# A change to a kernel

A Trainium2 kernel in Tile for eight cores. Each change is traced through the code before it is run; then its result is given, and at the end why.

## The inputs

From the reference program:

~~~python
kernel_name = 'mk_sandwich_d1_jaxref_r4_68d77b'
~~~

The reference program's inputs, by name, type and shape, before any split over the cores:

~~~text
L0_attn_x: bfloat16 [2, 4096, 256]
L0_attn_W_in: bfloat16 [256, 1024]
L0_attn_conv_w: bfloat16 [512, 1, 4]
L0_attn_conv_b: bfloat16 [512]
L0_attn_W_xproj: bfloat16 [512, 48]
L0_attn_W_dt: bfloat16 [16, 512]
L0_attn_b_dt: bfloat16 [512]
L0_attn_A_log: bfloat16 [512, 16]
L0_attn_D_skip: bfloat16 [512]
L0_attn_W_out: bfloat16 [512, 256]
L0_ffn_router: bfloat16 [256, 8]
L0_ffn_experts_gate: bfloat16 [8, 256, 128]
L0_ffn_experts_up: bfloat16 [8, 256, 128]
L0_ffn_experts_down: bfloat16 [8, 128, 256]
L0_ffn_shared_gate: bfloat16 [256, 256]
L0_ffn_shared_up: bfloat16 [256, 256]
L0_ffn_shared_down: bfloat16 [256, 256]
~~~

## The kernel

This version passes the check below. Lines that stand in the diff are not repeated here, as marked.

~~~python
import numpy as np
import concourse.bass as bass
import concourse.tile as tile
from concourse import mybir
from concourse.masks import make_identity
from concourse.expressions import smax
from contextlib import ExitStack
BF = mybir.dt.bfloat16
F32 = mybir.dt.float32
ALU = mybir.AluOpType
AF = mybir.ActivationFunctionType
NCH = 4
CH = 1024
# ... lines 14 to 20 stand in the diff
        "L0_attn_W_dt": (None, q),
        "L0_attn_b_dt": (q,),
        "L0_attn_A_log": (q, None),
        "L0_attn_D_skip": (q,),
    }
def kernel(tc, ins, outs):
    nc = tc.nc
# ... lines 28 to 67 stand in the diff
            return t16, t32
        cb16, cb32 = load_vec("cb", 4)
        S.dma_start(out=cb16[:], in_=ins["L0_attn_conv_b"].rearrange("(j p) -> p j", p=128))
# ... lines 71 to 94 stand in the diff
                                in_=ins[en][:, k * 128:(k + 1) * 128, :].rearrange("e p f -> p e f"))
# ... lines 96 to 123 stand in the diff
            rs = work.tile([128, n, 1], F32, name=name + "rs", tag="lnrs", bufs=4)
            for i, a in enumerate(src_list):
                V.bn_stats(st[:npart, i, :], a)
                V.bn_aggr(mv[:npart, i, :], st[:npart, i, :])
            if act:
                S.activation(rs[:npart], mv[:npart, :, 1:2], AF.Ln, bias=epst[:npart, 0:1])
                S.activation(rs[:npart], rs[:npart], AF.Exp, scale=-0.5)
            else:
                V.tensor_scalar(mv[:npart, :, 1:2], mv[:npart, :, 1:2], EPS, None, ALU.add)
                G.tensor_tensor(rs[:npart], mv[:npart, :, 1:2], mhalf[:npart, 0:n].unsqueeze(2), ALU.pow)
            if mask is not None:
                V.tensor_tensor(rs[:npart, 0, :], rs[:npart, 0, :], mask, ALU.mult)
            if not nbias:
                return mv, rs
            nb = work.tile([128, n, 1], F32, name=name + "nb", tag="lnnb", bufs=4)
            V.scalar_tensor_tensor(nb[:npart], mv[:npart, :, 0:1], -1.0, rs[:npart], ALU.mult, ALU.mult)
            return nb, rs
        def ln_apply(eng, dst, src, mv, rs, i, npart=128):
            if eng is V:
                eng.tensor_scalar(dst, src, mv[:npart, i, 0:1], rs[:npart, i, 0:1], ALU.subtract, ALU.mult)
            elif eng is S:
# ... lines 145 to 169 stand in the diff
            yield
            tp = psg.tile([128, 2, 2, 128], BF, name="tp", tag="g")
# ... lines 172 to 219 stand in the diff
                sl = slice(hf * 512, hf * 512 + 512)
                dp = psg.tile([128, 512], F32, name="dp", tag="g")
                T.matmul(dp[:], Wdt[:], dts[:, sl], start=True, stop=True)
                if hf == 0:
# ... lines 224 to 277 stand in the diff
            op = psg.tile([128, 2, 256], F32, name="op", tag="g")
            for b in range(2):
                for q in range(4):
                    T.matmul(op[:, b, :], yg_r[c][:, b * 4 + q, :], Wout[:, q, :], start=(q == 0), stop=(q == 3))
            nb, rs = ln_stats([op[:, b, :] for b in range(2)], 2, "l2", act=True, nbias=True)
            yield
            x1 = work.tile([128, 2, 256], F32, name="x1")
            for b in range(2):
                ln_apply(S, x1[:, b, :], op[:, b, :], nb, rs, b)
            G.tensor_tensor(x1[:], x1[:], xt[c][:], ALU.add)
            yield
            nb, rs = ln_stats([x1[:, b, :] for b in range(2)], 2, "l3", act=True, nbias=True)
            xn = work.tile([128, 2, 256], BF, name="xn2", bufs=1)
            for b in range(2):
                ln_apply(G, xn[:, b, :], x1[:, b, :], nb, rs, b)
            yield
            tp = psg.tile([128, 2, 2, 128], BF, name="tp2", tag="g")
            for k in range(2):
                for b in range(2):
                    T.transpose(tp[:, k, b, :], xn[:, b, k * 128:(k + 1) * 128], ident[:])
            xT = work.tile([128, 2, 2, 128], BF, name="xT", bufs=1)
            S.copy(xT[:], tp[:])
            lg = psg.tile([128, 2, 8], F32, name="lg", tag="g")
            for b in range(2):
                for k in range(2):
                    T.matmul(lg[:, b, :], xT[:, k, b, :], Wr[:, k, :], start=(k == 0), stop=(k == 1))
            m8 = work.tile([128, 2, 8], F32, name="m8")
            nm = work.tile([128, 2], F32, name="nm")
            for b in range(2):
                V.max(m8[:, b, :], lg[:, b, :])
            V.tensor_scalar(nm[:].unsqueeze(2), m8[:, :, 0:1], -1.0, None, ALU.mult)
            yield
            ex = work.tile([128, 2, 8], F32, name="ex")
            sm = work.tile([128, 2], F32, name="sm")
            rc = work.tile([128, 2], F32, name="rc")
            co = work.tile([128, 2, 8], F32, name="co")
            for b in range(2):
                S.activation(ex[:, b, :], lg[:, b, :], AF.Exp, bias=nm[:, b:b + 1], accum_out=sm[:, b:b + 1])
            V.reciprocal(rc[:], sm[:])
            for b in range(2):
                V.scalar_tensor_tensor(co[:, b, :], lg[:, b, :], m8[:, b, 1:2], ex[:, b, :], ALU.is_ge, ALU.mult)
                V.tensor_scalar(co[:, b, :], co[:, b, :], rc[:, b:b + 1], None, ALU.mult)
            yield
            sg = []
            for b in range(2):
                sgb = work.tile([128, 1280], BF, name="sg")
                sg.append(sgb)
                for (f0, fn) in FG:
                    gp = psg.tile([128, 512], F32, name="gp", tag="g")
# ... lines 327 to 336 stand in the diff
                    for k in range(2):
                        T.matmul(up[:, 0:fn], xT[:, k, b, :], Wgu[:, 1, k, f0:f0 + fn], start=(k == 0), stop=(k == 1))
                    e0, en = f0 // 128, fn // 128
                    if f0 == 1024:
                        V.tensor_tensor(h[:, 8:10, :].rearrange("p e f -> p (e f)"), sg[b][:, 1024:1280], up[:, 0:256], ALU.mult)
                    elif tail or f0 == 0:
                        for e in range(4):
                            V.scalar_tensor_tensor(h[:, e0 + e, :], sg[b][:, f0 + e * 128:f0 + (e + 1) * 128],
                                                   co[:, b, e0 + e:e0 + e + 1], up[:, e * 128:(e + 1) * 128], ALU.mult, ALU.mult)
                    else:
                        for e in range(4):
                            S.activation(uc[:, e0 + e, :], up[:, e * 128:(e + 1) * 128], AF.Copy,
# ... lines 349 to 449 stand in the diff
            next(pt)
        S.preload_act_table_set("silu_and_others")
        run(pt)
~~~

## The check

Each version is built for the chip and then run in the instruction-level simulator with its race detector on. The run must end, and the outputs must be finite and agree with the reference within bounds. A version can fail by a data race, a semaphore race, a deadlock, NaN or inf, wrong values, a read of memory that it has not written, or a refusal by the build. The simulator fills memory that was never written with NaN and refuses most reads of bytes that still belong to an earlier tile. Tile gives a tile its slot at its first write; tiles of one tag take their slots in the order in which the code first writes them, while other ready work may be reordered; a deadlock over slots is found when the kernel is built. The race detector takes semaphore waits and drains, with what follows from them, as order. Queue order serves between TensorE's matmuls and transposes, except in the row-tile case below; on another engine it does not order a compute instruction's write after an earlier compute instruction's read, whatever the distance. It also counts as data races, when nothing orders them, two engines on one PSUM bank and 32-partition quadrant, reads included; two matmuls from different row tiles of one tiling mode into one bank and quadrant; and two Pool instructions in which different Q7 cores both read or both write the same 16 partitions, the cores being counted from each operand's start partition. A wait on an engine's compute instruction covers its earlier compute instructions. Most reads of SBUF or PSUM bytes last written under another tensor's name are refused, padding included.

## Change 1, to the kernel above

~~~diff
--- before.py
+++ after.py
@@ -14,7 +14,8 @@
 TT = 128
 EPS = 1e-5
 LA = 5
-DAB = 7
+DAB = 8
+ENG = mybir.EngineType
 def input_shard_spec():
     q = ("core_b", "hbm")
     return {
@@ -28,40 +29,48 @@
     V, G, S, T, Y = nc.vector, nc.gpsimd, nc.scalar, nc.tensor, nc.sync
     out = outs[0]
     x = ins["L0_attn_x"]
-    mask_np = np.ones((8, 24, 1), np.float32)
-    mask_np[0, 0:6] = 0.0
+    mask_np = np.ones((8, 48, 1), np.float32)
+    mask_np[0, [0, 1, 2, 24, 25, 26]] = 0.0
     mask_tab = nc.inline_tensor(mask_np, name="halo_mask")
-    xd = [nc.dram_tensor(f"xd{c}", [96, 8, TT], BF) for c in range(NCH)]
+    xd = [nc.dram_tensor(f"xd{c}", [96, 2, 8, 64], BF) for c in range(NCH)]
+    db = nc.dram_tensor("db", [128, 8, 1024], BF)
     od = [nc.dram_tensor(f"od{c}", [8, 128, 512], BF) for c in range(NCH)]
     with ExitStack() as es:
         es.enter_context(nc.allow_non_contiguous_dma(reason="small parameter vectors"))
         es.enter_context(nc.allow_low_precision(reason="bf16 activations"))
-        es.enter_context(tc.manual_schedule(engines={mybir.EngineType.Activation}))
+        es.enter_context(tc.manual_schedule(engines={ENG.Activation, ENG.PE, ENG.DVE, ENG.Pool}))
         const = es.enter_context(tc.sbuf_pool(name="const", bufs=1))
         work = es.enter_context(tc.sbuf_pool(name="work", bufs=2))
         big = es.enter_context(tc.sbuf_pool(name="big", bufs=2))
         psy = es.enter_context(tc.psum_pool(name="psy", bufs=1))
-        psg = es.enter_context(tc.psum_pool(name="psg", bufs=6))
+        psg = es.enter_context(tc.psum_pool(name="psg", bufs=2))
+        psd = es.enter_context(tc.psum_pool(name="psd", bufs=2))
         S.preload_act_table_set("silu_and_others")
         pid = nc.sync.partition_id()
-        uz_r = [const.tile([128, 8, 256], BF, name=f"uzr{c}") for c in range(NCH)]
+        uz2 = [const.tile([128, 8, 256], BF, name=f"uzr{c}") for c in range(2)]
+        dg2 = [const.tile([128, 8, 1024], BF, name=f"dgr{c}") for c in range(2)]
+        uz_r = [uz2[c % 2] for c in range(NCH)]
+        dg_r = [dg2[c % 2] for c in range(NCH)]
         yg_r = [const.tile([128, 8, TT], BF, name=f"ygr{c}") for c in range(NCH)]
         xt = [const.tile([128, 2, 256], BF, name=f"xt{c}") for c in range(NCH)]
-        xh = const.tile([24, 256], BF, name="xh")
-        hmask = const.tile([24, 1], F32, name="hmask")
+        xh = const.tile([48, 256], BF, name="xh")
+        hmask = const.tile([48, 1], F32, name="hmask")
+        xv = x.rearrange("b (c g t) d -> c g t b d", c=NCH, g=2)
         def load_x(c):
-            Y.dma_start(out=xt[c][:], in_=x[:, bass.ds(pid * TT + c * CH, TT), :].rearrange("b t d -> t b d"))
+            for g in range(2):
+                Y.dma_start(out=xt[c][g * 64:(g + 1) * 64], in_=xv[c, g, bass.ds(pid * 64, 64)])
         load_x(0)
-        for c in range(NCH):
-            off = pid * TT + (c * CH - 3)
-            if c == 0:
-                off = smax(off, 0)
-            Y.dma_start(out=xh[c * 6:c * 6 + 6, :], in_=x[:, bass.ds(off, 3), :])
+        for b in range(2):
+            Y.dma_start(out=xh[b * 24:b * 24 + 3, :], in_=x[b, bass.ds(smax(pid * 64 - 3, 0), 3), :])
+            Y.dma_start(out=xh[b * 24 + 3:b * 24 + 24, :],
+                        in_=x[b, 509:509 + 7 * 512, :].rearrange("(k t) d -> k t d", t=512)[:, bass.ds(pid * 64, 3), :])
         Y.dma_start(out=hmask[:], in_=mask_tab[bass.ds(pid, 1), :, :].rearrange("o p f -> (o p) f"))
-        W_in_sb = const.tile([128, 2, 1024], BF, name="W_in_sb")
-        S.dma_start(out=W_in_sb[:], in_=ins["L0_attn_W_in"].rearrange("(k p) c -> p k c", p=128))
+        W_in_sb = work.tile([128, 2, 512], BF, name="W_in_sb", tag="dA", bufs=DAB)
+        S.dma_start(out=W_in_sb[:], in_=ins["L0_attn_W_in"][:, 0:512].rearrange("(k p) c -> p k c", p=128))
         cw = work.tile([128, 512, 4], BF, name="cw", tag="dA", bufs=DAB)
         S.dma_start(out=cw[:], in_=ins["L0_attn_conv_w"].rearrange("c o k -> (o c k)").partition_broadcast(128))
+        Wz = const.tile([128, 2, 512], BF, name="Wz")
+        S.dma_start(out=Wz[:], in_=ins["L0_attn_W_in"][:, 512:1024].rearrange("(k p) c -> p k c", p=128))
         def load_vec(name, n):
             t16 = const.tile([128, n], BF, name=name + "16")
             t32 = const.tile([128, n], F32, name=name + "32")
@@ -71,24 +80,33 @@
         Wx = const.tile([128, 4, 48], BF, name="Wx")
         S.dma_start(out=Wx[:], in_=ins["L0_attn_W_xproj"].rearrange("(j p) r -> p j r", p=128))
         Wdt = const.tile([48, 128], BF, name="Wdt")
-        V.memset(Wdt[:], 0.0)
-        S.dma_start(out=Wdt[0:16, :], in_=ins["L0_attn_W_dt"][:, :])
-        S.dma_start(out=Wdt[32:48, :], in_=ins["L0_attn_W_dt"][:, :])
         bd16, bd32 = load_vec("bd", 1)
-        S.dma_start(out=bd16[:], in_=ins["L0_attn_b_dt"].rearrange("(p o) -> p o", o=1))
         al16 = const.tile([128, 16], BF, name="al16")
-        S.dma_start(out=al16[:], in_=ins["L0_attn_A_log"][:, :])
         ds16, ds32 = load_vec("ds", 1)
-        S.dma_start(out=ds16[:], in_=ins["L0_attn_D_skip"].rearrange("(p o) -> p o", o=1))
-        for c in range(1, NCH):
-            load_x(c)
         Wout = const.tile([128, 4, 256], BF, name="Wout")
         Wr = const.tile([128, 2, 8], BF, name="Wr")
         Wgu = const.tile([128, 2, 2, 1280], BF, name="Wgu")
         Wd = const.tile([128, 10, 256], BF, name="Wd")
+        zt = work.tile([128, 1024], BF, name="zt", tag="dA", bufs=DAB)
+        ident = const.tile([128, 128], BF, name="ident")
+        make_identity(nc, ident[:])
+        V.memset(zt[:], 0.0)
+        V.memset(Wdt[:], 0.0)
+        Y.dma_start(out=db[:], in_=zt[:].unsqueeze(1).to_broadcast([128, 8, 1024]))
+        load_x(1)
+        Y.dma_start(out=Wdt[0:16, :], in_=ins["L0_attn_W_dt"][:, :])
+        Y.dma_start(out=Wdt[32:48, :], in_=ins["L0_attn_W_dt"][:, :])
+        Y.dma_start(out=bd16[:], in_=ins["L0_attn_b_dt"].rearrange("(p o) -> p o", o=1))
+        Y.dma_start(out=al16[:], in_=ins["L0_attn_A_log"][:, :])
+        Y.dma_start(out=ds16[:], in_=ins["L0_attn_D_skip"].rearrange("(p o) -> p o", o=1))
+        warm = psd.tile([128, 2, 512], F32, name="dbu")
+        for i in range(14):
+            T.matmul(warm[:, i % 2, :], ident[:], zt[:, 0:512], start=True, stop=True)
         def load_late():
             Y.dma_start(out=Wout[:], in_=ins["L0_attn_W_out"].rearrange("(j p) m -> p j m", p=128))
             Y.dma_start(out=Wr[:], in_=ins["L0_ffn_router"].rearrange("(k p) e -> p k e", p=128))
+            for c in range(2, NCH):
+                load_x(c)
             for w, (en, sn) in enumerate((("L0_ffn_experts_gate", "L0_ffn_shared_gate"), ("L0_ffn_experts_up", "L0_ffn_shared_up"))):
                 for k in range(2):
                     Y.dma_start(out=Wgu[:, w, k, 0:1024].rearrange("p (e f) -> p e f", e=8),
@@ -96,28 +114,26 @@
                 Y.dma_start(out=Wgu[:, w, :, 1024:1280], in_=ins[sn].rearrange("(k p) f -> p k f", p=128))
             Y.dma_start(out=Wd[:, 0:8, :], in_=ins["L0_ffn_experts_down"].rearrange("e p h -> p e h"))
             Y.dma_start(out=Wd[:, 8:10, :], in_=ins["L0_ffn_shared_down"].rearrange("(k p) h -> p k h", p=128))
-        ident = const.tile([128, 128], BF, name="ident")
-        make_identity(nc, ident[:])
         epst = const.tile([128, 1], F32, name="epst")
         V.memset(epst[:], EPS)
         mhalf = const.tile([128, 2], F32, name="mhalf")
         V.memset(mhalf[:], -0.5)
         W4 = const.tile([128, 4, 2, 512], BF, name="W4")
-        for kt in range(4):
-            for k in range(2):
-                eng = G if kt == 1 else V
-                eng.tensor_tensor(W4[:, kt, k, :], W_in_sb[:, k, 0:512], cw[:, :, kt], ALU.mult)
-        V.tensor_copy(cb32[:], cb16[:])
         Wx96 = const.tile([128, 4, 96], BF, name="Wx96")
         V.memset(Wx96[:], 0.0)
-        V.tensor_copy(Wx96[:, :, 0:32], Wx[:, :, 16:48])
-        V.tensor_copy(Wx96[:, :, 32:48], Wx[:, :, 0:16])
-        V.tensor_copy(Wx96[:, :, 64:80], Wx[:, :, 0:16])
-        V.tensor_copy(bd32[:], bd16[:])
-        V.tensor_copy(ds32[:], ds16[:])
         Aneg = const.tile([128, 16], F32, name="Aneg")
         Ddiag = const.tile([128, 128], BF, name="Ddiag")
-        V.tensor_scalar(Ddiag[:], ident[:], ds32[:, 0:1], None, ALU.mult)
+        def w4(eng, i):
+            eng.tensor_tensor(W4[:, i // 2, i % 2, :], W_in_sb[:, i % 2, 0:512], cw[:, :, i // 2], ALU.mult)
+        def small_consts():
+            V.tensor_copy(cb32[:], cb16[:])
+            V.tensor_copy(Wx96[:, :, 0:16], Wx[:, :, 32:48])
+            V.tensor_copy(Wx96[:, :, 32:48], Wx[:, :, 0:16])
+            V.tensor_copy(Wx96[:, :, 64:80], Wx[:, :, 0:16])
+        def small_consts2():
+            V.tensor_copy(bd32[:], bd16[:])
+            V.tensor_copy(ds32[:], ds16[:])
+            V.tensor_scalar(Ddiag[:], ident[:], ds32[:, 0:1], None, ALU.mult)
         def ln_stats(src_list, n, name, npart=128, mask=None, act=False, nbias=False):
             st = work.tile([128, n, 6], F32, name=name + "st", tag="lnst", bufs=4)
             mv = work.tile([128, n, 2], F32, name=name + "mv", tag="lnmv", bufs=4)
@@ -145,25 +161,31 @@
                 eng.activation(dst, src, AF.Identity, scale=rs[:npart, i, 0:1], bias=mv[:npart, i, 0:1])
             else:
                 eng.tensor_scalar(dst, src, rs[:npart, i, 0:1], mv[:npart, i, 0:1], ALU.mult, ALU.add)
-        haloT = const.tile([128, 2, 24], BF, name="haloT")
+        haloT = const.tile([128, 2, 48], BF, name="haloT")
         def halo():
-            mvh, rsh = ln_stats([xh[:, :]], 1, "h", npart=24, mask=hmask[:, 0:1])
-            xnh = const.tile([24, 256], BF, name="xnh")
-            ln_apply(V, xnh[:], xh[:], mvh, rsh, 0, npart=24)
-            hps = psg.tile([128, 2, 24], BF, name="hps", tag="g")
+            mvh, rsh = ln_stats([xh[:, :]], 1, "h", npart=48, mask=hmask[:, 0:1])
+            w4(V, 4)
+            xnh = const.tile([48, 256], BF, name="xnh")
+            ln_apply(V, xnh[:], xh[:], mvh, rsh, 0, npart=48)
+            hps = psg.tile([128, 2, 48], BF, name="hps", tag="g")
             for k in range(2):
-                T.transpose(hps[:, k, :], xnh[:, k * 128:(k + 1) * 128], ident[0:24, 0:24])
+                T.transpose(hps[:, k, :], xnh[:, k * 128:(k + 1) * 128], ident[0:48, 0:48])
             V.tensor_copy(haloT[:], hps[:])
         cc = es.enter_context(tc.collective(
             replica_groups=[list(range(8))],
-            shared_outs=[t[:] for t in uz_r] + [t[:] for t in yg_r] + [t[:] for t in xd] + [t[:] for t in od],
-            sems=4 * NCH))
-        def send(c, i, dst, src, acq, **kw):
-            inc = cc.remote_dma_broadcast_einops(dst, src, remote_sem=cc.sems[4 * c + i], **kw)
-            cc.wait_inc(cc.sems[4 * c + i], inc, acquire=[acq])
+            shared_outs=[t[:] for t in uz2] + [t[:] for t in dg2] + [t[:] for t in yg_r] + [t[:] for t in xd] + [t[:] for t in od],
+            sems=5 * NCH))
+        def send(c, i, dst, src, **kw):
+            return c, i, dst, cc.remote_dma_broadcast_einops(dst, src, remote_sem=cc.sems[5 * c + i], **kw)
+        def recv(tok, **kw):
+            c, i, dst, inc = tok
+            cc.wait_inc(cc.sems[5 * c + i], inc, acquire=[dst], **kw)
         def front(c):
             early = c == 0
             mv, rs = ln_stats([xt[c][:, b, :] for b in range(2)], 2, "l1", nbias=not early)
+            if early:
+                w4(V, 2)
+                w4(V, 3)
             xn = work.tile([128, 2, 256], BF, name="xn")
             for b in range(2):
                 ln_apply(V if early else G, xn[:, b, :], xt[c][:, b, :], mv, rs, b)
@@ -172,48 +194,81 @@
             for k in range(2):
                 for b in range(2):
                     T.transpose(tp[:, k, b, :], xn[:, b, k * 128:(k + 1) * 128], ident[:])
-            xnT = work.tile([128, 2, 2, 131], BF, name="xnT")
-            V.tensor_copy(xnT[:, :, :, 0:3], haloT[:, :, c * 6:c * 6 + 6].rearrange("p k (b i) -> p k b i", b=2))
-            S.copy(xnT[:, :, :, 3:131], tp[:])
+            xnT = work.tile([128, 2, 2, 2, 67], BF, name="xnT")
+            if early:
+                halo()
+                for i in range(5, 8):
+                    w4(V, i)
+                small_consts()
+            V.tensor_copy(xnT[:].rearrange("p k b g t -> p (k b) g t")[:, :, :, 0:3],
+                          haloT[:].rearrange("p k (b c g i) -> p (k b) c g i", b=2, c=NCH, g=2)[:, :, c])
+            S.copy(xnT[:].rearrange("p k b g t -> p (k b g) t")[:, :, 3:67],
+                   tp[:].rearrange("p k b (g t) -> p (k b g) t", g=2))
             yield
             us = work.tile([128, 8, 2, 128], BF, name="us")
             usv = us[:].rearrange("p (b j) w t -> p j w b t", b=2)
             for w in range(2):
                 for jj in range(2):
-                    ps = psg.tile([128, 2, 2, 128], F32, name="fps", tag="g")
+                    if c > 1:
+                        ps = psg.tile([128, 2, 2, 128], F32, name="fps", tag="g")
+                    elif jj == 0:
+                        pst = psd.tile([128, 4, 2, 128], F32, name="fps2", tag="dbu")
+                        ps = pst[:, 0:2]
+                    else:
+                        ps = pst[:, 2:4]
                     for j2 in range(2):
                         j = jj * 2 + j2
                         if w == 0:
                             for n in range(8):
                                 T.matmul(ps[:, j2], W4[:, n // 2, n % 2, j * 128:(j + 1) * 128],
-                                         xnT[:, n % 2, :, n // 2:n // 2 + 128], start=(n == 0), stop=(n == 7))
+                                         xnT[:, n % 2].rearrange("p b g t -> p (b g) t")[:, :, n // 2:n // 2 + 64],
+                                         start=(n == 0), stop=(n == 7))
                         else:
                             for k in range(2):
-                                T.matmul(ps[:, j2], W_in_sb[:, k, 512 + j * 128:512 + (j + 1) * 128],
-                                         xnT[:, k, :, 3:131], start=(k == 0), stop=(k == 1))
-                    if w == 0:
-                        for j2 in range(2):
-                            j = jj * 2 + j2
+                                T.matmul(ps[:, j2], Wz[:, k, j * 128:(j + 1) * 128],
+                                         xnT[:, k].rearrange("p b g t -> p (b g) t")[:, :, 3:67], start=(k == 0), stop=(k == 1))
+                    for j2 in range(2):
+                        j = jj * 2 + j2
+                        if w == 0:
                             S.activation(usv[:, j, w], ps[:, j2], AF.Silu, bias=cb32[:, j:j + 1])
-                    else:
-                        for j2 in range(2):
-                            S.activation(usv[:, jj * 2 + j2, w], ps[:, j2], AF.Silu)
-                if w == 0:
-                    xp = psg.tile([96, 2, 128], F32, name="xp", tag="g")
-                    for j in range(4):
-                        T.matmul(xp[:], Wx96[:, j, :], usv[:, j, 0], start=(j == 0), stop=(j == 3))
+                        else:
+                            S.activation(usv[:, j, w], ps[:, j2], AF.Silu)
+                    if c > 1:
+                        yield
+            if c > 1:
                 yield
-            xs = work.tile([96, 2, 4, 128], BF, name="xs")
+            xp = psg.tile([96, 2, 128], F32, name="xp", tag="g")
+            for j in range(4):
+                T.matmul(xp[:], Wx96[:, j, :], usv[:, j, 0], start=(j == 0), stop=(j == 3))
+            pb = psg.tile([128, 2, 16], F32, name="pb", tag="g")
+            for b in range(2):
+                for j in range(4):
+                    T.matmul(pb[:, b, :], us[:, b * 4 + j, 0, :], Wx[:, j, 16:32], start=(j == 0), stop=(j == 3))
+            bs = work.tile([128, 2, 16], BF, name="bs")
+            S.copy(bs[:], pb[:])
+            for b in range(2):
+                for g in range(2):
+                    Y.dma_start(out=bass.AP(db, g * 64 * 8192 + b * 4096, [[8192 + 16, 64], [1024, 4], [1, 16]]),
+                                in_=bs[g * 64:g * 64 + 64, b].unsqueeze(1).to_broadcast([64, 4, 16]))
+            xs = work.tile([96, 2, 4, 128], BF, name="xs", bufs=1)
             for b in range(2):
                 S.copy(xs[0:64, b], xp[0:64, b].unsqueeze(1).to_broadcast([64, 4, 128]))
                 V.tensor_tensor(xs[64:96, b], xp[64:96, b].unsqueeze(1).to_broadcast([32, 4, 128]),
                                 xs[32:64, b], ALU.subtract)
-            send(c, 0, xd[c][:], xs[:].rearrange("p b q t -> p (b q) t"), xd[c][:], rearrange="R p S t -> S p R t")
-            send(c, 1, uz_r[c][:], us[:].rearrange("p s w t -> p s (w t)"), uz_r[c][:], rearrange="R p S f -> S p R f")
-        delta, vv = {}, {}
+            if c > 1:
+                yield
+            recv(send(c, 0, xd[c][:], xs[:].rearrange("p b q (g t) -> p (b q) g t", g=2), rearrange="R p S g t -> S p g R t"))
+            recv(send(c, 1, uz_r[c][:], us[:].rearrange("p s w t -> p s (w t)"), rearrange="R p S f -> S p R f"))
+            if c == 0:
+                yield
+            recv(send(c, 4, dg_r[c][:], db[:], rearrange="R p S f -> S p R f"))
+        delta, vTs = {}, {}
+        dts0 = []
         def pre(c):
             dts = work.tile([48, CH], BF, name="dts", bufs=1)
-            Y.dma_start(out=dts[:], in_=xd[c][32:80].rearrange("p r t -> p (r t)"))
+            if c == 0:
+                dts0.append(dts)
+            Y.dma_start(out=dts[:], in_=xd[c][32:80].rearrange("p g r t -> p (g r t)"))
             yield
             dl = work.tile([128, CH], F32, name="delta")
             for hf in range(2):
@@ -224,54 +279,67 @@
                     S.preload_act_table_set("softplus")
                 S.activation(dl[:, sl], dp[:], AF.Softplus, bias=bd32[:, 0:1])
             S.preload_act_table_set("natural_log_exp_and_others")
-            v = work.tile([128, 8, 128], BF, name="v")
-            G.tensor_tensor(v[:], dl[:].rearrange("p (r t) -> p r t", r=8), uz_r[c][:, :, 0:128], ALU.mult)
-            delta[c], vv[c] = dl, v
-        bct = {}
-        def bc_load(g):
+            v = work.tile([128, 8, 128], BF, name="v", bufs=1)
+            for g in range(2):
+                (V if c == 0 else G).tensor_tensor(v[:, :, g * 64:(g + 1) * 64], dl[:, g * 512:(g + 1) * 512].rearrange("p (r t) -> p r t", r=8),
+                                uz_r[c][:, :, g * 64:(g + 1) * 64], ALU.mult)
+            delta[c] = dl
+            yield
+            vp = psg.tile([128, 8, 128], BF, name="vp", tag="g")
+            for r in range(8):
+                T.transpose(vp[:, r, :], v[:, r, :], ident[:])
+            vT = work.tile([128, 8, 128], BF, name="vT")
+            S.copy(vT[:], vp[:])
+            vTs[c] = vT
+        cts = {}
+        def c_load(g):
             c, n = divmod(2 * g, 16)
-            bt = big.tile([128, 2, CH], BF, name="Bbc", tag="Bbc", bufs=3)
-            Y.dma_start(out=bt[:], in_=xd[c][n:n + 2].rearrange("n r t -> n (r t)").partition_broadcast(128))
             ct = big.tile([128, 2, CH], BF, name="Cbc", tag="Cbc", bufs=3)
-            Y.dma_start(out=ct[:], in_=xd[c][16 + n:18 + n].rearrange("n r t -> n (r t)").partition_broadcast(128))
-            bct[g] = (bt, ct)
+            Y.dma_start(out=ct[:], in_=xd[c][n:n + 2].rearrange("n g r t -> n (g r t)").partition_broadcast(128))
+            cts[g] = ct
         dAt = {}
         def exp_(s):
             c, n = divmod(s, 16)
             dA = work.tile([128, CH], F32, name="dA", tag="dA", bufs=DAB)
             S.activation(dA[:], delta[c][:], AF.Exp, scale=Aneg[:, n:n + 1])
             dAt[s] = dA
-        yps, hls = {}, {}
-        cur = {}
-        def step(s):
+        yps, hls, dps, hcs = {}, {}, {}, {}
+        def fill(s):
             c, n = divmod(s, 16)
-            i = n % 2
-            bt, ct = bct[s // 2]
+            dp = psd.tile([128, 2, 512], F32, name="dbu")
+            dgv = dg_r[c][:].rearrange("p r (t n) -> p r n t", n=16)
+            for r in range(8):
+                for g in range(2):
+                    T.matmul(dp[:, g, r * 64:r * 64 + 64], vTs[c][g * 64:g * 64 + 64, r, :],
+                             dgv[g * 64:g * 64 + 64, r, n, :], start=True, stop=True)
+            dps[s] = dp
+        def scan(s):
+            c, n = divmod(s, 16)
+            if n == 0:
+                hls[c] = work.tile([128, 16], BF, name="hls")
+            h = big.tile([128, CH], BF, name="h", bufs=3)
+            V.tensor_tensor_scan(h[:], dAt[s][:], dps[s][:].rearrange("p g f -> p (g f)"),
+                                 0.0 if c == 0 else hls[c - 1][:, n:n + 1], ALU.mult, ALU.add)
+            hc = work.tile([128, CH], BF, name="hc", bufs=3)
+            G.tensor_tensor(hc[:], h[:], cts[s // 2][:, n % 2, :], ALU.mult)
+            if c < NCH - 1:
+                G.tensor_copy(hls[c][:, n:n + 1], h[:, CH - 1:CH])
+            hcs[s] = hc
+        def yacc(s):
+            c, n = divmod(s, 16)
             if n == 0:
                 yps[c] = psy.tile([128, 2, 512], F32, name="yp")
-                hls[c] = work.tile([128, 16], BF, name="hls")
                 for hf in range(2):
-                    T.matmul(yps[c][:, hf, :], Ddiag[:], uz_r[c][:, hf * 4:hf * 4 + 4, 0:128], start=True, stop=False)
-            if i == 0:
-                dBu = big.tile([128, 2, CH], BF, name="dBu")
-                V.tensor_tensor(dBu[:], vv[c][:].rearrange("p r t -> p (r t)").unsqueeze(1).to_broadcast([128, 2, CH]),
-                                bt[:], ALU.mult)
-                cur["dBu"] = dBu
-                cur["h"] = big.tile([128, 2, CH], BF, name="h")
-            h = cur["h"]
-            V.tensor_tensor_scan(h[:, i, :], dAt[s][:], cur["dBu"][:, i, :],
-                                 0.0 if c == 0 else hls[c - 1][:, n:n + 1], ALU.mult, ALU.add)
-            if c < NCH - 1:
-                if i == 1:
-                    G.tensor_copy(hls[c][:, n - 1:n + 1].unsqueeze(2), h[:, :, CH - 1:CH])
-            hc = work.tile([128, CH], BF, name="hc", bufs=3)
-            G.tensor_tensor(hc[:], h[:, i, :], ct[:, i, :], ALU.mult)
+                    T.matmul(yps[c][:, hf, :], Ddiag[:], uz_r[c][:, :, hf * 64:hf * 64 + 64], start=True, stop=False)
             for hf in range(2):
-                T.matmul(yps[c][:, hf, :], ident[:], hc[:, hf * 512:(hf + 1) * 512], start=False, stop=(n == 15))
+                T.matmul(yps[c][:, hf, :], ident[:], hcs[s][:, hf * 512:(hf + 1) * 512], start=False, stop=(n == 15))
+        ytok = {}
         def fin(c):
-            yg = work.tile([128, 8, 128], BF, name="yg")
-            V.tensor_tensor(yg[:], yps[c][:].rearrange("p h (r t) -> p (h r) t", t=128), uz_r[c][:, :, 128:256], ALU.mult)
-            send(c, 2, yg_r[c][:], yg[:], yg_r[c][:], rearrange="R p S t -> S p R t")
+            yg = work.tile([128, 8, 128], BF, name="yg", bufs=1)
+            for g in range(2):
+                V.tensor_tensor(yg[:, :, g * 64:g * 64 + 64], yps[c][:, g].rearrange("p (r t) -> p r t", r=8),
+                                uz_r[c][:, :, 128 + g * 64:192 + g * 64], ALU.mult)
+            ytok[c] = send(c, 2, yg_r[c][:], yg[:], rearrange="R p S t -> S p R t")
         FG = ((0, 512), (512, 512), (1024, 256))
         def post(c):
             tail = c == NCH - 1
@@ -327,10 +395,10 @@
                     for k in range(2):
                         T.matmul(gp[:, 0:fn], xT[:, k, b, :], Wgu[:, 0, k, f0:f0 + fn], start=(k == 0), stop=(k == 1))
                     S.activation(sgb[:, f0:f0 + fn], gp[:, 0:fn], AF.Silu)
-            yield
-            fo = psg.tile([128, 2, 256], F32, name="fo", tag="g")
-            for b in range(2):
-                h = work.tile([128, 10, 128], BF, name="ffh")
+                    yield
+            ff = work.tile([128, 2, 256], F32, name="ff", bufs=1)
+            for b in range(2):
+                h = sg[b][:].rearrange("p (e f) -> p e f", e=10)
                 uc = work.tile([128, 10, 128], BF, name="ffu", bufs=1)
                 for (f0, fn) in FG:
                     up = psg.tile([128, 512], F32, name="up", tag="g")
@@ -349,101 +417,140 @@
                                          scale=co[:, b, e0 + e:e0 + e + 1])
                         V.tensor_tensor(h[:, e0:e0 + 4, :], sg[b][:, f0:f0 + 512].rearrange("p (e f) -> p e f", e=4),
                                         uc[:, e0:e0 + 4, :], ALU.mult)
-                yield
+                    yield
                 hT = work.tile([128, 10, 128], BF, name="hT", bufs=1)
                 for e0, en in ((0, 5), (5, 5)):
                     hp = psg.tile([128, 5, 128], BF, name="hp", tag="g")
                     for e in range(en):
                         T.transpose(hp[:, e, :], h[:, e0 + e, :], ident[:])
                     S.copy(hT[:, e0:e0 + en, :], hp[:, 0:en, :])
+                yield
+                fo = psg.tile([128, 256], F32, name="fo", tag="g")
                 for e in range(10):
-                    T.matmul(fo[:, b, :], hT[:, e, :], Wd[:, e, :], start=(e == 0), stop=(e == 9))
+                    T.matmul(fo[:], hT[:, e, :], Wd[:, e, :], start=(e == 0), stop=(e == 9))
+                S.copy(ff[:, b, :], fo[:])
                 yield
-            mv, rs = ln_stats([fo[:, b, :] for b in range(2)], 2, "l4", nbias=not tail)
+            mv, rs = ln_stats([ff[:, b, :] for b in range(2)], 2, "l4", nbias=not tail)
             x2 = work.tile([128, 2, 256], F32, name="x2", bufs=1)
             ob = work.tile([128, 2, 256], BF, name="ob")
             for b in range(2):
-                ln_apply(V if tail else S, x2[:, b, :], fo[:, b, :], mv, rs, b)
+                ln_apply(V if tail else G, x2[:, b, :], ff[:, b, :], mv, rs, b)
             (V if tail else G).tensor_tensor(ob[:], x2[:], x1[:], ALU.add)
-            send(c, 3, od[c][:], ob[:].rearrange("p b d -> p (b d)"), od[c][:], repeat="R p f -> S R p f")
-            yield
-            for b in range(2):
-                Y.dma_start(out=out[b, c * CH:(c + 1) * CH, :].rearrange("(r p) d -> r p d", r=8),
-                            in_=od[c][:, :, b * 256:(b + 1) * 256])
+            recv(send(c, 3, od[c][:], ob[:].rearrange("p b d -> p (b d)"), repeat="R p f -> S R p f"))
+            yield
+            for b in range(2):
+                for g in range(2):
+                    Y.dma_start(out=out[b, c * CH + g * 512:c * CH + (g + 1) * 512, :].rearrange("(r t) d -> r t d", r=8),
+                                in_=od[c][:, g * 64:g * 64 + 64, b * 256:(b + 1) * 256])
         def run(g):
             for _ in g:
                 pass
-        halo()
-        run(front(0))
+        w4(G, 0)
+        w4(V, 1)
+        f0 = front(0)
+        for _ in range(3):
+            next(f0, None)
         load_late()
-        f1 = front(1)
-        next(f1)
-        next(f1)
-        next(f1)
-        next(f1)
-        next(f1, None)
+        small_consts2()
         p0 = pre(0)
         next(p0)
-        bc_load(0)
-        bc_load(1)
-        run(p0)
-        S.activation(Aneg[:], al16[:], AF.Exp)
-        V.tensor_scalar(Aneg[:], Aneg[:], -1.0, None, ALU.mult)
-        NS = 16 * NCH
-        for s in range(LA):
-            exp_(s)
+        c_load(0)
+        c_load(1)
+        dchk = const.tile([48, 1], BF, name="dchk")
         gens = {}
         def adv(kind, c):
             if kind == "silu":
                 S.preload_act_table_set("silu_and_others")
-                return
-            if kind == "exp":
-                S.preload_act_table_set("natural_log_exp_and_others")
-                return
-            if not 0 <= c < NCH:
-                return
-            mk = {"F": front, "P": post, "D": pre}[kind]
-            if (kind, c) not in gens:
-                gens[(kind, c)] = mk(c)
-            next(gens[(kind, c)], None)
-        plan = {n: [] for n in range(16)}
-        def at(n, *a):
-            plan[n].append(a)
-        at(1, "F", 2)
-        at(2, "P", -1)
-        at(3, "P", -1)
-        at(3, "F", 2)
-        at(4, "P", -1)
-        at(4, "D", 1)
-        at(5, "P", -1)
-        at(6, "P", -1)
-        at(7, "silu", 0)
-        at(7, "P", -1)
-        at(7, "F", 2)
-        at(8, "F", 2)
-        at(8, "D", 1)
-        at(9, "F", 2)
-        at(9, "P", -1)
-        at(10, "P", -1)
-        at(11, "P", -1)
-        at(12, "P", -1)
-        at(13, "P", -1)
-        at(14, "P", -1)
+            elif kind == "fin":
+                if c >= 0:
+                    fin(c)
+            elif kind == "ywait":
+                if c >= 0:
+                    recv(ytok[c], block_collective=True)
+            elif 0 <= c < NCH:
+                mk = {"F": front, "P": post, "D": pre}[kind]
+                if (kind, c) not in gens:
+                    gens[(kind, c)] = mk(c)
+                next(gens[(kind, c)], None)
+        gens[("F", 0)] = f0
+        f1 = gens[("F", 1)] = front(1)
+        next(f1)
+        next(f1)
+        G.tensor_copy(dchk[:], dts0[0][:, 0:1])
+        run(f0)
+        run(f1)
+        next(p0)
+        S.activation(Aneg[:], al16[:], AF.Exp)
+        V.tensor_scalar(Aneg[:], Aneg[:], -1.0, None, ALU.mult)
+        run(p0)
+        NS = 16 * NCH
+        ne = [0]
+        def exps(upto):
+            while ne[0] <= min(upto, NS - 1):
+                exp_(ne[0])
+                ne[0] += 1
+        exps(LA - 1)
+        fill(0)
+        pa = {n: [] for n in range(16)}
+        pb = {n: [] for n in range(16)}
+        def at(d, n, *acts):
+            for a in acts:
+                k, _, dd = a.partition(":")
+                d[n].append((k, int(dd or 0)))
+        at(pa, 0, "P:-2")
+        at(pa, 1, "P:-2")
+        at(pa, 2, "fin:-1", "P:-2")
+        at(pa, 3, "F:2", "P:-2")
+        at(pa, 5, "ywait:-1", "F:1", "P:-1")
+        at(pb, 5, "F:2")
+        at(pa, 6, "P:-1")
+        at(pa, 7, "P:-1", "P:-2")
+        at(pb, 7, "D:1")
+        at(pa, 8, "P:-1")
+        at(pa, 9, "P:-1", "silu", "F:2")
+        at(pb, 9, "F:2")
+        at(pa, 10, "F:2", "F:2", "P:-1")
+        at(pb, 10, "P:-1", "P:-1")
+        at(pa, 11, "P:-1", "P:-1", "P:-1")
+        at(pb, 11, "D:1")
+        at(pa, 12, "F:2", "P:-1")
+        at(pb, 12, "P:-1")
+        at(pa, 13, "D:1", "P:-1")
+        at(pb, 13, "P:-1")
+        at(pa, 14, "P:-1", "P:-1")
+        at(pa, 15, "P:-1")
+        def target(s):
+            c, n = divmod(s, 16)
+            if n < 8:
+                return s + LA
+            if n < 11:
+                return c * 16 + 15
+            return s + LA
         for s in range(NS):
             c, n = divmod(s, 16)
-            if n % 2 == 0 and s // 2 + 2 < NS // 2:
-                bc_load(s // 2 + 2)
-            if s + LA < NS:
-                exp_(s + LA)
-            step(s)
-            for kind, dc in plan[n]:
-                if kind == "silu" and c == NCH - 1 and False:
+            for kind, dc in pa[n]:
+                if kind == "F" and dc == 1 and c == 0:
                     continue
                 adv(kind, c + dc)
-                if kind == "D" and n == 8 and c == NCH - 1:
-                    adv("exp", 0)
-            if n == 15:
-                fin(c)
+            if n % 2 == 0 and s // 2 + 2 < NS // 2:
+                c_load(s // 2 + 2)
+            if n != 11:
+                exps(target(s))
+            if s + 1 < NS:
+                fill(s + 1)
+            scan(s)
+            if s >= 2:
+                yacc(s - 2)
+            for kind, dc in pb[n]:
+                adv(kind, c + dc)
+            if n == 11:
+                exps(target(s))
+        yacc(NS - 2)
+        yacc(NS - 1)
+        fin(NCH - 1)
+        for _ in range(30):
+            adv("P", NCH - 2)
+        recv(ytok[NCH - 1])
         S.preload_act_table_set("natural_log_exp_and_others")
         pt = post(NCH - 1)
         for _ in range(5):
~~~

### Trace

1. The hunks in order.
- Constants: `DAB` 7 to 8, and `ENG` is added.
- Setup: halo mask becomes 48 rows, `xd` becomes [96,2,8,64], and new DRAM `db` is added. PE, DVE and Pool join the manual schedule. `psg` goes from 6 to 2 bufs and new `psd` has 2. `uz_r` and new `dg_r` alternate over two tiles. `load_x` and the halo loads use 64-token groups, and W_in is split into `W_in_sb` (tag dA) and `Wz`.
- Weights: DMAs move to `Y`, `zt` zeroes `db`, and warm matmuls are added.
- Constants work becomes `w4`, `small_consts` and `small_consts2`. `haloT` becomes 48 wide. `send` splits into `send`/`recv`, with 5 semaphores per chunk.
- `front`: new PSUM sources, new `pb`/`bs`, diagonal writes to `db`, a third send, and new `yield`s.
- `pre` makes `vT`; `bc_load` becomes `c_load`; `step` becomes `fill`, `scan` and `yacc`; `fin` sends without waiting.
- `post`: more `yield`s, `h` aliases `sg`, and `fo` is copied to `ff`.
- Driver: new plans `pa` and `pb`, and a new main loop.

2. PSUM banks. `psy` holds [128,2,512] F32, two banks. `psg` holds tiles of at most 2 KiB (`vp`: 8*128*2 = 2048 bytes), so two banks. `psd` holds `dbu`, 4 KiB by two bufs, four banks; `fps2` is 4*2*128*4 = 4 KiB under the same tag. The sum is 8 of 8, which fits.

3. Does `fill` put two row tiles into one bank? `vTs[c][g * 64:g * 64 + 64, r, :]` selects row tile g, and its output is `dp[:, g, r * 64:r * 64 + 64]`, which is bank g. The Trainium skill's PSUM page says different row tiles on one bank collide; here g=0 and g=1 lie in different banks. Closed by the `g` index.

4. Can two `g` slots deadlock? Tiles that live across a `yield` are `op` (segments 1 to 2 of `post`) and `lg` (4 to 5). One post has finished its `op` before it opens `lg`, and the older post is past both. In the early front, `tp` and `hps` are live together, which is two. `xp` with `pb` is also two, in one segment; in chunk 1 it falls at n=5 after the older post's late segments. That placement needs the count of step 6, so it is left until there.

5. The diagonal in `db`. The AP starts at `g * 64 * 8192 + b * 4096` with steps 8192+16, 1024 and 1. For g=1, t=63, b=1, j=3 it hits row 127, column block 7, elements 1008 to 1023. This is inside [128,8,1024]. `fill` reads `(t n)` with n=16, so row t finds B at t*16+n and zeros elsewhere, from `zt`. The layout agrees.

6. Do the generators get as many `next` calls as they have segments? `post` has yields: 5 up to `co`, 6 in the gate loop, 5 per b over two b, and 1 after the send: 22 yields, 23 segments. Plan for `P:-1`: n=5,6,7,8,9 give 5; n=10 gives 3; n=11 gives 3; n=12 gives 2; n=13 gives 2; n=14 gives 2; n=15 gives 1: 18. `P:-2`: n=0,1,2,3,7 give 5. The total 23 matches.

7. `pre`: yields after the `dts` load and after `v`, so 3 segments. `D:1` comes at pb7, pb11 and pa13, which is 3. It matches, and `vTs[c+1]` exists before `fill(s + 1)` at n=15.

8. `front` for c=0 and 1. Loop yields are off. c=0: yields after LN, after `xnT`, and `if c == 0:`; three `next` calls and `run(f0)` finish it. c=1: two `next` calls and `run(f1)` finish it. Both sides send everything.

9. `front` for c=2 and 3. Yield 1 follows the LN. Yield 2 follows `xnT`. Inside the `jj` loop `if c > 1: yield` runs four times: yields 3 to 6. After both loops, at function level, `if c > 1: yield` is yield 7, with nothing between yield 6 and it. Then come `xp`, `pb`, `bs`, the `db` writes and `xs`, then `if c > 1: yield`, yield 8. Only after that come `recv(send(c, 0, xd[c][:], ...))`, the `uz_r` send and the `dg_r` send. So there are 9 segments.

10. Calls for `("F", 2)`: during c=0 `F:2` stands at pa3 (1), pb5 (1), pa9 (1), pb9 (1), pa10 (2) and pa12 (1), which makes 7. During c=1 `F:1` stands at pa5 (1); during c=0 it is skipped. The total is 8, each `adv` doing one `next`. Is the generator advanced elsewhere? `run(f0)` and `run(f1)` cover chunks 0 and 1 only, and the tail loop calls `adv("P", NCH - 2)` only. None advances it.

11. Trips by hand: pa3 LN, pb5 transposes, pa9 w=0 jj=0, pb9 w=0 jj=1, pa10 both w=1 halves, pa12 the empty segment from yield 6 to 7, and next chunk's pa5 the `xp` to `xs` segment, stopping at yield 8. Segment 9 never runs. The three sends of chunk 2 are never emitted; front(3) gets the same 8 calls and stops there too.

12. Who then writes `xd[2]`? Its only writer is that send. At c=1, n=7 `D:1` runs `pre(2)`: `Y.dma_start(out=dts[:], in_=xd[c][32:80]...)`. It has no writer in the program. `c_load` at n=12 of chunk 1 (s=28, s//2+2 = 16, so c=2) reads `xd[2][0:2]` too. `xd[2]` is a DRAM tensor that nobody wrote. No wait on its semaphores exists either, since `recv` sits in the same lost line, so nothing hangs there. `dg_r[2]` and `uz_r[2]` alias the chunk 0 tiles and would hold stale but written data.

13. Remaining places. `halo` rows: 509 + 3584 = 4093, within 4096. The step 4 question: at c=1, n=5 `op` may be live with `xp` and `pb`? `F:1` is listed before `P:-1`, so `op` opens afterwards, and no third tile is live. Space: `dg2` adds 32 KiB, and a rough total near 195 KiB stays under about 208.

14. Weighing. The fault of steps 9 to 12 lies on every schedule: `xd[2]` is read, never written. The simulator's fill there is NaN, which would spread through `dts` and softplus, so a NaN report is the close alternative name; the first event is the read of unwritten memory. No race or deadlock found comes earlier. The forecast is a failure at the load of `xd[2]`.

Verdict before the run: it reads memory that it has not written, or goes out of bounds (chance of passing: 6 in 100).

### Result

The version produced NaN or inf.

~~~text
concourse.bass_interp.WorkerFailure: Worker process crashed during simulation: 1 (exit code 1), 2 (exit code 1), 3 (exit code 1), 4 (exit code 1), 5 (exit code 1), 6 (exit code 1), 7 (exit code 1), 8 (exit code 1)
Worker 1 raised bass_rust.NonfiniteError: xd2 has 49152 nan elements, 100%
(The other workers' errors are in this exception's `raised`, and on stderr.)
~~~

## Trying a fix

Steps 9 to 12 found this fault. "xd2 has 49152 nan elements, 100%" is the `dts` load `xd[c][32:80]` for chunk 2: 48 rows by 1024 are 49152 elements. Eight `F` calls meet nine segments, so its send is never emitted. Dropping the empty yield keeps the sends behind `ywait:-1`.

~~~diff
--- before.py
+++ after.py
@@ -236,6 +236,4 @@
                     if c > 1:
                         yield
-            if c > 1:
-                yield
             xp = psg.tile([96, 2, 128], F32, name="xp", tag="g")
             for j in range(4):
~~~

Chunks 2 and 3 now have eight segments for eight calls. `xp` to `xs` run at n=12, the three sends at n=5 of the next chunk, after the y wait and before `D:1` at n=7. At n=12 no `g` tile stays live across a yield, so `xp` and `pb` find their two slots, and `xs` was sent by then. What remains is a hidden fault in the reuse of `db`, `uz2` or `dg2`, which the first run never reached. Chance of passing: 77 in 100.

The patched version passed the check.

The pass confirms that eight segments for eight calls let chunks 2 and 3 send in time; it is no run on a chip. The patch cures the fault. It moves the `xp` to `xs` work from n=5 to n=12; a second `F:1` after `ywait:-1` would also give nine calls for nine segments, but that was not run. The forecast's "which the first run never reached" is false for `db`: `front(1)` already rewrote it after chunk 0's send. It holds for `uz2` and `dg2`.

## Why change 1 failed

The deciding rule comes from the code: each `adv` of an F, P or D entry whose chunk lies in `0 <= c < NCH` makes one `next(..., None)`, and a generator left unfinished raises nothing. Before the change `front` had four yields, five segments, and `F` for chunks 2 and 3 was listed five times, at n=1, 3, 7, 8 and 9. On a chip the harm is real (not run): `pre(2)` would compute from bytes nobody sent.

The trace in hindsight. The cause was right, but the verdict named the wrong kind of failure. Steps 9 to 12 decided it. Step 14 weighed both names and chose the wrong one: the read of the unwritten `xd2` does come first, but the run reports it as nonfinite values, the NaN fill itself, and at `xd2`, not after a spread through `dts` and softplus. Step 4 is false in "in chunk 1 it falls at n=5 after the older post's late segments": at c=1 `P:-2` means chunk -1, which `0 <= c < NCH` drops, so no older post exists; at c=2 one of its segments still follows at n=7. Step 13's "near 195 KiB" is a guess without a sum; that the simulation started shows that the build accepted the space. The counts of steps 6 and 7 hold, and the patched version leaves them as they are.

To carry over. When a change spreads a generator over a hand-written plan of `next` calls, count its segments, empty ones included, against the calls per chunk, and check that the last segment, here the sends, runs before the first reader.
